# A change to a kernel

A Trainium2 kernel in Tile for eight cores. Each change is traced through the code before it is run; then its result is given, and at the end why.

## The inputs

From the reference program:

~~~python
kernel_name = 'mk_adaln_d1_jaxref_r4_52799d'
~~~

The reference program's inputs, by name, type and shape, before any split over the cores:

~~~text
L0_attn_x: bfloat16 [16, 512, 256]
L0_attn_Wq: bfloat16 [256, 256]
L0_attn_Wk: bfloat16 [256, 256]
L0_attn_Wv: bfloat16 [256, 256]
L0_attn_Wg: bfloat16 [256, 256]
L0_attn_Wgt: bfloat16 [256, 16]
L0_attn_Wo: bfloat16 [256, 256]
L0_ffn_W_r: bfloat16 [256, 256]
L0_ffn_W_k: bfloat16 [256, 256]
L0_ffn_W_v: bfloat16 [256, 256]
L0_ffn_mu_r: bfloat16 [256]
L0_ffn_mu_k: bfloat16 [256]
L0_c: bfloat16 [16, 256]
L0_wmod: bfloat16 [256, 1536]
~~~

## The kernel

This version passes the check below.

~~~python
from contextlib import nullcontext
import ml_dtypes
import numpy as np
import concourse.bass as bass
from concourse import mybir
from concourse.libnrt import (
    TRN2_NUM_CORES_PER_NODE,
    PhysicalAddress,
    get_dma_mask_from_physical,
    logical_to_physical_core_id,
)
F = mybir.ActivationFunctionType
A = mybir.AluOpType
ET = mybir.EngineType
BF = mybir.dt.bfloat16
F32 = mybir.dt.float32
X = mybir.AxisListType.X
BIG = 30000.0
def input_shard_spec():
    eight = ("core_a", "core_b", "hbm")
    return {"L0_attn_x": (eight, None, None), "L0_c": (eight, None)}
def _consts():
    p = np.arange(128)
    same = (p[:, None] // 64) == (p[None, :] // 64)
    k, j = p[:, None] % 64, p[None, :] % 64
    ident = np.eye(128)
    lx = (same & (k > j)) / 16.0
    up = (same & (k <= j)) / 16.0
    i64 = np.arange(64)
    mneg = np.where((p[:, None] % 64) > i64[None, :], -BIG, 0.0)
    t1 = ((p[:, None] % 64) <= i64[None, :]).astype(np.float64)
    hp = np.arange(128)
    bmask = ((p[:, None] // 16) == (hp[None, :] // 16)).astype(np.float64)
    ones = np.ones((128, 8))
    return np.concatenate([ident, lx, up, mneg, t1, bmask, ones], axis=1).astype(ml_dtypes.bfloat16)
def _parity():
    p = np.arange(128)
    odd = (p // 16) % 2
    return np.stack([1 - odd, odd], axis=1).astype(np.float32)
def weave(*streams):
    streams = [[g, n, 0.0, True] for g, n in streams]
    while any(s[3] for s in streams):
        s = min((s for s in streams if s[3]), key=lambda s: s[2])
        s[2] += 1.0 / s[1]
        try:
            next(s[0])
        except StopIteration:
            s[3] = False
def chain(*gens):
    for g in gens:
        yield from g
def run(g):
    for _ in g:
        pass
def kernel(tc, ins, outs):
    nc = tc.nc
    out = outs[0]
    x_d, c_d, wm_d = ins["L0_attn_x"], ins["L0_c"], ins["L0_wmod"]
    cst = _consts()
    cst_d = nc.inline_tensor(cst, name="consts")
    par_d = nc.inline_tensor(_parity(), name="parity")
    NB, T = 2, 512
    NODE = TRN2_NUM_CORES_PER_NODE
    def phys(lg, odd):
        return logical_to_physical_core_id(lg, odd, trn_type="TRN2")
    same = all(phys(g, 0) == phys(g, 1) for g in range(NODE))
    arms = NODE if same else 4 * NODE
    with (
        tc.sbuf_pool(name="const", bufs=1) as cp,
        tc.sbuf_pool(name="work", bufs=2) as wp,
        tc.sbuf_pool(name="small", bufs=3) as sp,
        tc.psum_pool(name="ps", bufs=1) as pp,
    ):
        def ps(shape, dtype=F32, tag="P"):
            return pp.tile(shape, dtype, name="ps" + tag, tag=tag, bufs=4 if tag == "A" else 1)
        recv = [cp.tile([128, 7, 512], BF, name=f"recv{k}") for k in range(4)]
        with tc.collective(replica_groups=[list(range(8))], shared_outs=[r[:] for r in recv], sems=5) as cc:
            xs = [cp.tile([128, 4, 256], BF, name=f"xs{b}") for b in range(NB)]
            cT = cp.tile([128, 2, 2], BF, name="cT")
            cs = cp.tile([128, cst.shape[1]], BF, name="cs")
            par = cp.tile([128, 2], F32, name="par")
            wm = cp.tile([128, 2, 1536], BF, name="wm")
            names = dict(g="L0_attn_Wg", o="L0_attn_Wo", r="L0_ffn_W_r", k="L0_ffn_W_k", v="L0_ffn_W_v", q="L0_attn_Wq")
            w = {n: cp.tile([128, 2, 256], BF, name="w" + n) for n in names}
            wkv = cp.tile([128, 2, 512], BF, name="wkv")
            wgt = cp.tile([128, 2, 16], BF, name="wgt")
            mu = cp.tile([128, 2, 2], BF, name="mu")
            def wload(eng, dst, name):
                eng.dma_start(out=dst, in_=ins[name][:, :].rearrange("(t p) n -> p t n", p=128))
            wmr = wm_d[:, :].rearrange("(t p) n -> p t n", p=128)
            xr = x_d[:, :, :].rearrange("b (t p) d -> b p t d", p=128)
            nc.sync.dma_start(out=xs[0][:, 0:2, :], in_=xr[0, :, 0:2, :])
            for b in range(NB):
                nc.scalar.dma_start(out=cT[:, :, b], in_=c_d[b, :].rearrange("(t p) -> p t", p=128))
            nc.sync.dma_start(out=xs[0][:, 2:4, :], in_=xr[0, :, 2:4, :])
            nc.scalar.dma_start(out=cs[:], in_=cst_d[:, :])
            nc.sync.dma_start(out=wm[:, :, 0:512], in_=wmr[:, :, 0:512])
            nc.sync.dma_start(out=xs[1][:], in_=xr[1])
            wload(nc.sync, wgt[:], "L0_attn_Wgt")
            wload(nc.sync, w["q"][:], names["q"])
            wload(nc.sync, wkv[:, :, 0:256], "L0_attn_Wk")
            wload(nc.sync, wkv[:, :, 256:512], "L0_attn_Wv")
            nc.sync.dma_start(out=par[:], in_=par_d[:, :])
            nc.sync.dma_start(out=wm[:, :, 512:1536], in_=wmr[:, :, 512:1536])
            for n in ("g", "o", "r", "k", "v"):
                wload(nc.sync, w[n][:], names[n])
            for i, n in enumerate(["L0_ffn_mu_r", "L0_ffn_mu_k"]):
                nc.sync.dma_start(out=mu[:, :, i], in_=ins[n][:].rearrange("(t p) -> p t", p=128))
            ident, lx, up = cs[:, 0:128], cs[:, 128:256], cs[:, 256:384]
            mneg, t1 = cs[:, 384:448], cs[:, 448:512]
            bmask, ones = cs[:, 512:640], cs[:, 640:641]
            order = {}
            order["set"] = nc.scalar.preload_act_table_set("natural_log_exp_and_others")
            zer = cp.tile([128, 512], BF, name="zer")
            a0 = [cp.tile([128, 2, 32, 7], F32, name=f"a0_{b}") for b in range(NB)]
            nc.gpsimd.memset(zer[:].bitcast(F32), 0.0)
            for b in range(NB):
                nc.gpsimd.memset(a0[b][:], 0.0)
            eps5 = cp.tile([128, 1], F32, name="eps5")
            nc.vector.memset(eps5[:], 1e-5)
            c40 = cp.tile([128, 1], F32, name="c40")
            nc.vector.memset(c40[:], 40.0)
            def newton(m, n):
                y = sp.tile([128, n], F32, name=f"ny{n}", bufs=4)
                t = sp.tile([128, n], F32, name=f"nt{n}")
                I32 = mybir.dt.int32
                nc.vector.tensor_scalar(y[:].bitcast(I32), m.bitcast(I32), -0.5, 1597463007.0, A.mult, A.add)
                for _ in range(2):
                    nc.vector.tensor_tensor(t[:], y[:], y[:], A.mult)
                    nc.vector.scalar_tensor_tensor(t[:], t[:], -0.5, m, A.mult, A.mult)
                    nc.vector.scalar_tensor_tensor(y[:], t[:], 1.5, y[:], A.add, A.mult)
                return y
            cTf = cT[:].rearrange("p a b -> p (a b)")
            th = sp.tile([128, 4], F32, name="th")
            s2 = sp.tile([128, 2, 2], F32, name="s2")
            sc = cp.tile([128, 2, 2, 2], BF, name="sc")
            modf = cp.tile([128, 6, 2, 2], F32, name="modf")
            def mod_feature(types):
                n = len(types)
                pm = ps([128, n, 2, 4])
                for i, ty in enumerate(types):
                    for ct in range(2):
                        for kt in range(2):
                            nc.tensor.matmul(pm[:, i, ct], wm[:, kt, ty * 256 + ct * 128: ty * 256 + ct * 128 + 128], sc[:, kt].rearrange("p a b -> p (a b)"), start=kt == 0, stop=kt == 1)
                dst = modf[:, types[0]:types[0] + n]
                nc.vector.tensor_reduce(dst.rearrange("p i c b -> p (i c) b"), pm[:].rearrange("p i c (a b) -> p (i c) b a", a=2), X, A.add)
                for ty in (1, 4):
                    if ty in types:
                        nc.vector.tensor_scalar(modf[:, ty], modf[:, ty], 1.0, None, A.add)
            def modulation():
                nc.scalar.activation(th[:], cTf, F.Exp, scale=-1.0)
                nc.vector.tensor_scalar(th[:], th[:], 1.0, None, A.add)
                nc.vector.reciprocal(th[:], th[:])
                nc.vector.tensor_tensor(s2[:].rearrange("p a b -> p (a b)"), th[:], cTf, A.mult)
                nc.vector.tensor_copy(sc[:, :, 0], s2[:])
                nc.vector.tensor_tensor(sc[:, :, 1], s2[:], sc[:, :, 0], A.subtract)
                mod_feature([0, 1])
            def layernorm_tiles(src_tiles, xn, after, norm=None):
                n = len(src_tiles)
                st = sp.tile([128, n, 6], F32, name=f"st{n}")
                mv = sp.tile([128, n, 2], F32, name=f"mv{n}")
                rs = sp.tile([128, n], F32, name=f"rs{n}")
                for t, s in enumerate(src_tiles):
                    with tc.issue_after(order["xn"].ins) if after == "set" and "xn" in order else nullcontext():
                        nc.vector.bn_stats(st[:, t], s)
                    nc.vector.bn_aggr(mv[:, t], st[:, t])
                with tc.issue_after(order[after].ins):
                    nc.scalar.activation(rs[:], mv[:, :, 1], F.Ln, bias=eps5[:, 0:1])
                order["rs"] = nc.scalar.activation(rs[:], rs[:], F.Exp, scale=-0.5)
                for t, s in enumerate(src_tiles if norm is None else norm):
                    order["xn"] = nc.vector.tensor_scalar(xn[:, t], s, mv[:, t, 0:1], rs[:, t:t + 1], A.subtract, A.mult)
            hT = [cp.tile([128, 2, T], BF, name=f"hT{b}") for b in range(NB)]
            lsg = [cp.tile([128, 4, 16], BF, name=f"lsg{b}") for b in range(NB)]
            def ln1(b):
                xn = wp.tile([128, 4, 256], BF, name="xn")
                layernorm_tiles([xs[b][:, t, :] for t in range(4)], xn, "set")
                yield
                pt = ps([128, 2, T], BF, tag="PQ"[b])
                for ct in range(2):
                    for t in range(4):
                        nc.tensor.transpose(pt[:, ct, 128 * t:128 * t + 128], xn[:, t, 128 * ct:128 * ct + 128], ident)
                    if ct:
                        nc.vector.tensor_scalar(hT[b][:, ct], pt[:, ct], modf[:, 1, ct, b:b + 1], modf[:, 0, ct, b:b + 1], A.mult, A.add)
                    else:
                        nc.scalar.activation(hT[b][:, ct], pt[:, ct], F.Identity, bias=modf[:, 0, ct, b:b + 1], scale=modf[:, 1, ct, b:b + 1])
                yield
            def gates(b):
                pz = ps([128, 64], tag="PQ"[b])
                for t in range(4):
                    for ct in range(2):
                        nc.tensor.matmul(pz[:, 16 * t:16 * t + 16], hT[b][:, ct, 128 * t:128 * t + 128], wgt[:, ct], start=ct == 0, stop=ct == 1)
                az = sp.tile([128, 64], F32, name="az")
                zz = sp.tile([128, 64], F32, name="zz")
                nc.scalar.activation(az[:], pz[:], F.Abs)
                nc.vector.tensor_scalar(zz[:], pz[:], 0.0, None, A.min)
                nc.scalar.activation(az[:], az[:], F.Exp, scale=-1.0)
                order["ln", b] = nc.scalar.activation(az[:], az[:], F.Ln, bias=1.0)
                nc.vector.tensor_tensor(lsg[b][:].rearrange("p a b -> p (a b)"), zz[:], az[:], A.subtract)
                yield
            kx = [cp.tile([128, 2, 2, T], BF, name=f"kx{b}") for b in range(NB)]
            qT = [cp.tile([128, 2, T], BF, name=f"qT{b}") for b in range(NB)]
            qd = [cp.tile([128, 2, T], BF, name=f"qd{b}") for b in range(NB)]
            vn = [cp.tile([128, 4, 256], BF, name=f"vn{b}") for b in range(NB)]
            epq = [cp.tile([128, 4], F32, name=f"epq{b}") for b in range(NB)]
            Sx = [cp.tile([128, 2, 7, 128], BF, name=f"Sx{b}") for b in range(NB)]
            mid = {}
            def front_a(b):
                h, lg = hT[b], lsg[b]
                ebc = wp.tile([128, 2, T], BF, name="ebc")
                edk = wp.tile([128, 4, 16], F32, name="edk")
                gx = wp.tile([128, 4, 16, 16], BF, name="gx", bufs=1)
                nc.vector.tensor_copy(gx[:], lg[:].unsqueeze(3).to_broadcast([128, 4, 16, 16]))
                for g in range(2):
                    pq = ps([128, T], tag="A")
                    for ct in range(2):
                        nc.tensor.matmul(pq[:], w["q"][:, ct, 128 * g:128 * g + 128], h[:, ct], start=ct == 0, stop=ct == 1)
                    nc.scalar.activation(qT[b][:, g], pq[:], F.Copy)
                    pk = ps([128, T], tag="A")
                    for ct in range(2):
                        nc.tensor.matmul(pk[:], wkv[:, ct, 128 * g:128 * g + 128], h[:, ct], start=ct == 0, stop=ct == 1)
                    nc.scalar.activation(kx[b][:, 0, g], pk[:], F.Copy, scale=par[:, 0:1])
                    nc.vector.tensor_scalar(kx[b][:, 1, g], pk[:], par[:, 1:2], None, A.mult)
                    yield
                    pe = ps([128, T], tag="A")
                    for t in range(4):
                        nc.tensor.matmul(pe[:, 128 * t:128 * t + 128], gx[:, t, 8 * g:8 * g + 8, :].rearrange("p a b -> p (a b)"), up, start=True, stop=True)
                    nc.scalar.activation(ebc[:, g], pe[:], F.Exp)
                    if g == 0:
                        pd = ps([128, 64], tag="A")
                        nc.tensor.matmul(pd[:], lx, lg[:].rearrange("p a b -> p (a b)"), start=True, stop=True)
                        nc.scalar.activation(edk[:].rearrange("p a b -> p (a b)"), pd[:], F.Exp)
                    yield
                nc.vector.tensor_tensor(qd[b][:], qT[b][:], ebc[:], A.mult)
                kd = wp.tile([128, 4, 256], BF, name="kd")
                ss = sp.tile([128, 2, 4], F32, name="ss")
                junk = sp.tile([128, 256], BF, name="junk", bufs=1)
                vr = wp.tile([128, 4, 256], BF, name="vr")
                for t in range(4):
                    pkv = ps([128, 512], tag="A")
                    for ct in range(2):
                        nc.tensor.matmul(pkv[:], h[:, ct, 128 * t:128 * t + 128], wkv[:, ct], start=ct == 0, stop=ct == 1)
                    for i in range(2):
                        nc.scalar.activation(junk[:], pkv[:, 256 * i:256 * i + 256], F.Square, accum_out=ss[:, i, t:t + 1])
                    nc.vector.tensor_tensor(kd[:, t].rearrange("p (h d) -> p h d", d=16), pkv[:, 0:256].rearrange("p (h d) -> p h d", d=16), edk[:, t].unsqueeze(2).to_broadcast([128, 16, 16]), A.mult)
                    if t % 2:
                        nc.vector.tensor_copy(vr[:, t], pkv[:, 256:512])
                    else:
                        nc.scalar.activation(vr[:, t], pkv[:, 256:512], F.Copy)
                    yield
                mid[b] = ebc, kd, ss, vr
            def front_b(b):
                ebc, kd, ss, vr = mid[b]
                ms = sp.tile([128, 2, 4], F32, name="ms")
                nc.vector.tensor_scalar(ms[:], ss[:], 1.0 / 256.0, 1e-6, A.mult, A.add)
                nc.vector.tensor_tensor(ms[:, 0], ms[:, 0], ms[:, 1], A.mult)
                if b:
                    rk = sp.tile([128, 4], F32, name="rk")
                    with tc.issue_after(order["six"].ins):
                        nc.scalar.activation(rk[:], ms[:, 0], F.Ln)
                    nc.scalar.activation(rk[:], rk[:], F.Exp, scale=-0.5)
                else:
                    rk = newton(ms[:, 0], 4)
                pkvs = [ps([128, 4, 2, 32], tag=tg) for tg in ("PQ" if b else "AO")]
                for t in range(4):
                    nc.vector.tensor_scalar(vn[b][:, t], vr[:, t], rk[:, t:t + 1], None, A.mult)
                    for c in range(2):
                        r = slice(64 * c, 64 * c + 64)
                        for g in range(2):
                            for hp in range(4):
                                h0 = 16 * (8 * g + 2 * hp)
                                nc.tensor.matmul(pkvs[c][32 * hp:32 * hp + 32, t, g], kd[r, t, h0:h0 + 32], vn[b][r, t, h0:h0 + 32], start=True, stop=True, tile_position=(64 * c, 32 * hp))
                yield
                ebn = ebc[:].rearrange("p g (n i) -> p g n i", i=64)
                for g in range(2):
                    nc.vector.tensor_copy(a0[b][:, g, :, 1:7], ebn[:, g, 1:7, 63].unsqueeze(1).to_broadcast([128, 32, 6]))
                kvs = wp.tile([128, 2, 32, 7], F32, name="kvs", bufs=1)
                for c in range(2):
                    n = 4 - c
                    for g in range(2):
                        nc.scalar.activation(kvs[:, g, :, c::2], pkvs[c][:, 0:n, g, :].rearrange("p n e -> p e n"), F.Copy)
                S = wp.tile([128, 2, 32, 7], F32, name="S", bufs=1)
                nc.vector.tensor_tensor_scan(S[:].rearrange("p g e n -> p (g e n)"), a0[b][:].rearrange("p g e n -> p (g e n)"), kvs[:].rearrange("p g e n -> p (g e n)"), 0.0, A.mult, A.add)
                for g in range(2):
                    eng = nc.vector if g == 0 or b == 0 else nc.gpsimd
                    eng.tensor_tensor(
                        Sx[b][:, g].rearrange("p n (a e) -> p n a e", e=32),
                        S[:, g].rearrange("p e n -> p n e").unsqueeze(2).to_broadcast([128, 7, 4, 32]),
                        bmask.rearrange("p (a e) -> p a e", e=32).unsqueeze(1).to_broadcast([128, 7, 4, 32]),
                        A.mult,
                    )
                yield
                sq = wp.tile([128, 2, T], BF, name="sq", bufs=1)
                nc.gpsimd.tensor_tensor(sq[:], qT[b][:], qT[b][:], A.mult)
                pss = ps([128, 4], tag="A")
                for t in range(4):
                    for g in range(2):
                        nc.tensor.matmul(pss[:, t:t + 1], sq[:, g, 128 * t:128 * t + 128], ones, start=g == 0, stop=g == 1)
                nc.vector.tensor_scalar(epq[b][:], pss[:], 16e-6 / 256.0, 16e-12, A.mult, A.add)
                yield
            wob = [cp.tile([128, 2, 256], BF, name=f"wob{b}") for b in range(NB)]
            wvb = [cp.tile([128, 2, 256], BF, name=f"wvb{b}") for b in range(NB)]
            wrk = cp.tile([128, 2, 2, 2, 256], BF, name="wrk")
            def setup():
                mod_feature([2, 3, 4, 5])
                om = sp.tile([128, 2, 2], F32, name="om")
                mf = sp.tile([128, 2, 2], F32, name="mf")
                nc.vector.tensor_scalar(om[:].rearrange("p a b -> p (a b)"), mu[:].rearrange("p a b -> p (a b)"), -1.0, 1.0, A.mult, A.add)
                nc.vector.tensor_copy(mf[:], mu[:])
                yield
                woT = cp.tile([128, 2, 256], BF, name="woT")
                for i, n in enumerate(["r", "k", "o"]):
                    pt = ps([128, 2, 256], BF, tag="PQP"[i])
                    for ct in range(2):
                        for dt in range(2):
                            nc.tensor.transpose(pt[:, ct, 128 * dt:128 * dt + 128], w[n][:, dt, 128 * ct:128 * ct + 128], ident)
                    if i == 2:
                        nc.vector.tensor_copy(woT[:], pt[:])
                    else:
                        for ct in range(2):
                            nc.vector.tensor_scalar(wrk[:, i, 0, ct], pt[:, ct], mf[:, ct, i:i + 1], None, A.mult)
                            nc.vector.tensor_scalar(wrk[:, i, 1, ct], pt[:, ct], om[:, ct, i:i + 1], None, A.mult)
                    yield
                gsl = modf[:, 2::3].rearrange("p i c b -> p i (c b)")
                gs = sp.tile([128, 2, 4], F32, name="gs")
                gm = sp.tile([128, 2, 4], F32, name="gm")
                nc.vector.tensor_scalar(gs[:], gsl, 0.0, 0.5, A.is_ge, A.subtract)
                nc.vector.tensor_tensor(gm[:], gsl, gs[:], A.mult)
                nc.vector.tensor_scalar(gm[:], gm[:], 0.125, 2.0, A.max, A.mult)
                nc.vector.tensor_tensor(gm[:], gm[:], gs[:], A.mult)
                nc.vector.tensor_scalar(gm[:, 1, 0::2], gm[:, 1, 0::2], 2.0, None, A.mult)
                for b in range(NB):
                    for i, dsts, src in ((0, wob, woT), (1, wvb, w["v"])):
                        dg = sp.tile([128, 2, 128], BF, name="dg", bufs=2)
                        for dt in range(2):
                            nc.vector.tensor_scalar(dg[:, dt], ident, gm[:, i, 2 * dt + b:2 * dt + b + 1], None, A.mult)
                        pw = ps([128, 2, 256], tag="PQ"[i])
                        for ct in range(2):
                            for dt in range(2):
                                nc.tensor.matmul(pw[:, ct, 128 * dt:128 * dt + 128], src[:, dt, 128 * ct:128 * ct + 128], dg[:, dt], start=True, stop=True)
                        nc.scalar.activation(dsts[b][:], pw[:], F.Copy)
                        yield
            x1 = [cp.tile([128, 4, 256], BF, name=f"x1_{b}") for b in range(NB)]
            h2T = [cp.tile([128, 2, T + 1], BF, name=f"h2T{b}") for b in range(NB)]
            for b in range(NB):
                nc.vector.memset(h2T[b][:, :, 0:1], 0.0)
            pos, sgs = {}, {}
            Ds = {}
            def decay(b, l):
                Vs = []
                for u in range(2):
                    V = wp.tile([128, 16, 64], BF, name="V", bufs=4)
                    nc.gpsimd.tensor_tensor(V[:], lsg[b][:, 2 * l + u].unsqueeze(2).to_broadcast([128, 16, 64]), t1.unsqueeze(1).to_broadcast([128, 16, 64]), A.mult)
                    Vs.append(V[:].rearrange("p (g k r) i -> p k g r i", g=2, k=4))
                for hp in range(4):
                    pE = ps([128, 2, 4, 64], tag="E")
                    nc.tensor.matmul(pE[:], ident, mneg.unsqueeze(1).to_broadcast([128, 8, 64]), start=True, stop=False)
                    for u in range(2):
                        nc.tensor.matmul(pE[:, u], lx, Vs[u][:, hp], start=False, stop=u == 1)
                    D = cp.tile([128, 2, 2, 2, 64], BF, name=f"D{b}{l}{hp}")
                    nc.scalar.activation(D[:].rearrange("p u g r i -> p (u g r i)"), pE[:].rearrange("p u a i -> p (u a i)"), F.Exp)
                    Ds[b, l, hp] = D
                    yield
            def attend(b, l):
                po = ps([128, 2, 256], tag="O")
                pos[b, l] = po
                fresh = [True, True]
                for u in range(2):
                    for c in range(2):
                        n = 4 * l + 2 * u + c
                        if n > 0:
                            for g in range(2):
                                nc.tensor.matmul(po[64 * c:64 * c + 64, u, 128 * g:128 * g + 128], qd[b][:, g, 64 * n:64 * n + 64], Sx[b][:, g, n - 1], start=fresh[c], stop=False)
                                fresh[c] = False
                yield
                pAs = [ps([128, 2, 2, 2, 64], tag="A") for _ in range(4)]
                for u in range(2):
                    for c in range(2):
                        n = 4 * l + 2 * u + c
                        for g in range(2):
                            for r in range(2):
                                for hp in range(4):
                                    q = slice(32 * hp, 32 * hp + 32)
                                    nc.tensor.matmul(pAs[hp][64 * c:64 * c + 64, u, g, r], kx[b][q, r, g, 64 * n:64 * n + 64], qT[b][q, g, 64 * n:64 * n + 64], start=True, stop=True, tile_position=(32 * hp, 64 * c))
                yield
                for hp in range(4):
                    AT = wp.tile([128, 2, 2, 2, 64], BF, name="AT", bufs=3)
                    nc.vector.tensor_tensor(AT[:], pAs[hp][:], Ds[b, l, hp][:], A.mult)
                    for u in range(2):
                        for g in range(2):
                            for r in range(2):
                                hd = 8 * g + 2 * hp + r
                                for c in range(2):
                                    q = slice(64 * c, 64 * c + 64)
                                    nc.tensor.matmul(po[q, u, 16 * hd:16 * hd + 16], AT[q, u, g, r], vn[b][q, 2 * l + u, 16 * hd:16 * hd + 16], start=False, stop=hp == 3 and u == 1 and g == 1 and r == 1, tile_position=(64 * c, 64 * c))
                    yield
            def gate(b, l):
                pg = ps([128, 2, 256], tag="Q" if l else "P")
                for u in range(2):
                    t = 2 * l + u
                    for ct in range(2):
                        nc.tensor.matmul(pg[:, u], hT[b][:, ct, 128 * t:128 * t + 128], w["g"][:, ct], start=ct == 0, stop=ct == 1)
                tg = wp.tile([128, 512], BF, name="tg")
                sg = cp.tile([128, 512], BF, name=f"sg{b}{l}")
                sgs[b, l] = sg
                pgf = pg[:].rearrange("p c f -> p (c f)")
                with tc.issue_after(order["ln", 1].ins):
                    order["tanh"] = nc.scalar.activation(tg[:], pgf, F.Tanh, scale=0.5)
                nc.vector.scalar_tensor_tensor(sg[:], tg[:], 1.0, pgf, A.add, A.mult)
                yield
            rsos = {}
            def pre(b, l):
                po, sg = pos[b, l], sgs[b, l]
                osq = wp.tile([128, 512], BF, name="osq")
                nc.scalar.activation(osq[:], po[:].rearrange("p c f -> p (c f)"), F.Square)
                y0 = wp.tile([128, 512], BF, name="y0", bufs=4)
                nc.vector.tensor_tensor(y0[:], po[:].rearrange("p c f -> p (c f)"), sg[:], A.mult)
                so = sp.tile([128, 2, 16], F32, name="so")
                nc.vector.tensor_reduce(so[:].rearrange("p c h -> p (c h)"), osq[:].rearrange("p (a e) -> p a e", e=16), X, A.add)
                so2 = sp.tile([128, 2, 16], F32, name="so2")
                nc.vector.scalar_tensor_tensor(so2[:], so[:], 1.0 / 16.0, epq[b][:, 2 * l:2 * l + 2].unsqueeze(2).to_broadcast([128, 2, 16]), A.mult, A.add)
                so2f = so2[:].rearrange("p c h -> p (c h)")
                rso = sp.tile([128, 32], F32, name="rso", bufs=4)
                with tc.issue_after(order["six"].ins):
                    nc.scalar.activation(rso[:], so2f, F.Ln)
                nc.scalar.activation(rso[:], rso[:], F.Exp, scale=-0.5)
                rsos[b, l] = y0, rso
                yield
            def post(b, l):
                main = "PQ"[l]
                side = "A" if b and l else "E"
                y0, rso = rsos[b, l]
                y = wp.tile([128, 2, 256], BF, name="y")
                eng = nc.vector if b else nc.gpsimd
                eng.tensor_tensor(y[:].rearrange("p c (h e) -> p (c h) e", e=16), y0[:].rearrange("p (a e) -> p a e", e=16), rso[:].unsqueeze(2).to_broadcast([128, 32, 16]), A.mult)
                pt = ps([128, 2, 2, 128], BF, tag=main)
                for ct in range(2):
                    for u in range(2):
                        nc.tensor.transpose(pt[:, ct, u], y[:, u, 128 * ct:128 * ct + 128], ident)
                yT = wp.tile([128, 2, 2, 128], BF, name="yT")
                nc.scalar.activation(yT[:], pt[:], F.Copy)
                px = ps([128, 2, 256], tag="A" if b else main)
                nc.tensor.matmul(px[:], ident, xs[b][:, 2 * l:2 * l + 2], start=True, stop=False)
                for u in range(2):
                    for ct in range(2):
                        nc.tensor.matmul(px[:, u], yT[:, ct, u], wob[b][:, ct], start=False, stop=u == 1 and ct == 1)
                nc.scalar.activation(x1[b][:, 2 * l:2 * l + 2], px[:], F.Copy)
                yield
                xn2 = wp.tile([128, 2, 256], BF, name="xn2")
                layernorm_tiles([px[:, u] for u in range(2)], xn2, "six", norm=[x1[b][:, 2 * l + u] for u in range(2)])
                pt2 = ps([128, 2, 2, 128], BF, tag=main)
                for ct in range(2):
                    for u in range(2):
                        nc.tensor.transpose(pt2[:, ct, u], xn2[:, u, 128 * ct:128 * ct + 128], ident)
                    hd, hs = h2T[b][:, ct, 1 + 256 * l:257 + 256 * l], pt2[:, ct].rearrange("p u i -> p (u i)")
                    if b and ct:
                        nc.vector.tensor_scalar(hd, hs, modf[:, 4, ct, b:b + 1], modf[:, 3, ct, b:b + 1], A.mult, A.add)
                    else:
                        nc.scalar.activation(hd, hs, F.Identity, bias=modf[:, 3, ct, b:b + 1], scale=modf[:, 4, ct, b:b + 1])
                yield
                h2 = h2T[b]
                pK = ps([128, 2, 256], tag=main)
                for dt in range(2):
                    k = 0
                    for sft in range(2):
                        for ct in range(2):
                            o = 1 - sft + 256 * l
                            nc.tensor.matmul(pK[:, dt], wrk[:, 1, sft, ct, 128 * dt:128 * dt + 128], h2[:, ct, o:o + 256], start=k == 0, stop=k == 3)
                            k += 1
                kr = wp.tile([128, 2, 256], BF, name="kr")
                nc.scalar.activation(kr[:], pK[:], F.Relu)
                ka = wp.tile([128, 2, 256], BF, name="ka")
                (nc.vector if b else nc.gpsimd).tensor_tensor(ka[:], kr[:], kr[:], A.mult)
                pR = ps([128, 2, 256], tag=side)
                for u in range(2):
                    k = 0
                    for sft in range(2):
                        for ct in range(2):
                            o = 1 - sft + 256 * l + 128 * u
                            nc.tensor.matmul(pR[:, u], h2[:, ct, o:o + 128], wrk[:, 0, sft, ct], start=k == 0, stop=k == 3)
                            k += 1
                rt = wp.tile([128, 512], BF, name="rt")
                if b:
                    with tc.issue_after(order["tset"].ins):
                        nc.scalar.activation(rt[:], pR[:].rearrange("p u f -> p (u f)"), F.Tanh, scale=0.5)
                    yield
                    yield from finish(b, l, ka, rt)
                    return
                re = wp.tile([128, 512], F32, name="re")
                nc.scalar.activation(re[:], pR[:].rearrange("p u f -> p (u f)"), F.Relu, bias=c40[:, 0:1])
                nc.scalar.activation(re[:], re[:], F.Exp, scale=-1.0, bias=c40[:, 0:1])
                nc.scalar.activation(re[:], re[:], F.Ln, bias=1.0)
                nc.scalar.activation(rt[:], re[:], F.Exp, scale=-1.0)
                yield
                yield from finish(b, l, ka, rt)
            def finish(b, l, ka, rt):
                pV = ps([128, 2, 256], tag="PQ"[l])
                for u in range(2):
                    for dt in range(2):
                        nc.tensor.matmul(pV[:, u], ka[:, dt, 128 * u:128 * u + 128], wvb[b][:, dt], start=dt == 0, stop=dt == 1)
                f1 = wp.tile([128, 2, 256], BF, name="f1")
                ob = wp.tile([128, 2, 256], BF, name="ob", bufs=4)
                obs[b, l] = ob
                nxt = None
                parts = [slice(0, 1), slice(1, 2)] if b and l else [slice(0, 2)]
                for us in parts:
                    rts = rt[:].rearrange("p (u f) -> p u f", f=256)[:, us]
                    with tc.issue_after(nxt.ins) if nxt is not None else nullcontext():
                      if b:
                        nc.vector.scalar_tensor_tensor(f1[:, us], rts, 1.0, pV[:, us], A.add, A.mult)
                      else:
                        nc.vector.tensor_tensor(f1[:, us], pV[:, us], rts, A.mult)
                    nxt = nc.vector.tensor_tensor(ob[:, us], f1[:, us], x1[b][:, 2 * l + us.start:2 * l + us.stop], A.add)
                for us in parts:
                    send(b, l, ob, us)
                yield
            obs = {}
            def send(b, l, ob, us):
                k = 2 * b + l
                fs = slice(256 * us.start, 256 * us.stop)
                for arm in tc.SwitchCoreId([ET.Pool], n=arms):
                    odd = arm.node_id_4 & 1
                    r = arm.logical % 8
                    root = phys(arm.logical - r, odd)
                    if r:
                        pa = PhysicalAddress.from_phys(root)
                        cc.remote_dma(recv[k][:, r - 1, fs], ob[:, us].rearrange("p u f -> p (u f)"), remote_sem=cc.sems[k + us.start], pid=pa.pnc, routing_id=pa.rid, dma_engine_mask=get_dma_mask_from_physical(arm.pa.phys, root))
            def collect(b, l):
                k = 2 * b + l
                rows = out[:, :, :].rearrange("(s b) t d -> b t s d", b=2)
                for arm in tc.SwitchCoreId([ET.Pool, ET.SP] + ([ET.Activation] if b and l else []), n=arms):
                    odd = arm.node_id_4 & 1
                    base = arm.logical - arm.logical % 8
                    if arm.logical == base:
                        root = phys(base, odd)
                        total = sum(bin(get_dma_mask_from_physical(phys(base + s, odd), root)).count("1") for s in range(1, 8))
                        eng = nc.scalar if b and l else nc.sync
                        eng.dma_start(out=out[b, 256 * l:256 * l + 256, :].rearrange("(u p) d -> p u d", p=128), in_=obs[b, l][:])
                        cc.wait_entry_barrier(synchronizes=[recv[k][:]])
                        for u in range(2):
                            if u == 0:
                                cc.wait_inc(cc.sems[k], total, acquire=[recv[k][:, :, 0:256 if b and l else 512]])
                            elif b and l:
                                cc.wait_inc(cc.sems[k + 1], total, acquire=[recv[k][:, :, 256:512]])
                            t0 = 256 * l + 128 * u
                            eng.dma_start(out=rows[b, t0:t0 + 128, 1:8, :], in_=recv[k][:, :, 256 * u:256 * u + 256])
            g0 = ln1(0)
            next(g0)
            modulation()
            run(g0)
            run(gates(0))
            run(ln1(1))
            run(gates(1))
            weave((front_a(0), 8), (chain(decay(0, 0), decay(0, 1)), 8))
            run(front_a(1))
            weave((front_b(0), 2), (chain(gate(0, 0), gate(0, 1)), 2))
            run(attend(0, 0))
            weave((setup(), 8), (chain(gate(1, 0), gate(1, 1)), 2))
            with tc.issue_after(order["tanh"].ins):
                order["six"] = nc.scalar.preload_act_table_set("natural_log_exp_and_others")
            run(pre(0, 0))
            run(decay(1, 0))
            run(front_b(1))
            run(decay(1, 1))
            run(attend(0, 1))
            run(pre(0, 1))
            weave((post(0, 0), 5), (post(0, 1), 5), (chain(attend(1, 0), pre(1, 0), attend(1, 1), pre(1, 1)), 14))
            collect(0, 0)
            collect(0, 1)
            pa, pb = post(1, 0), post(1, 1)
            for g in (pa, pb):
                next(g)
                next(g)
            with tc.issue_after(order["rs"].ins):
                order["tset"] = nc.scalar.preload_act_table_set("exp_and_others")
            run(pa)
            run(pb)
            collect(1, 0)
            collect(1, 1)
~~~

## The check

Each version is built for the chip and then run in the instruction-level simulator with its race detector on. The run must end, and the outputs must be finite and agree with the reference within bounds. A version can fail by a data race, a semaphore race, a deadlock, NaN or inf, wrong values, a read of memory that it has not written, or a refusal by the build. The simulator fills memory that was never written with NaN and refuses most reads of bytes that still belong to an earlier tile. Tile gives a tile its slot at its first write; tiles of one tag take their slots in the order in which the code first writes them, while other ready work may be reordered; a deadlock over slots is found when the kernel is built. The race detector takes semaphore waits and drains, with what follows from them, as order. Queue order serves between TensorE's matmuls and transposes, except in the row-tile case below; on another engine it does not order a compute instruction's write after an earlier compute instruction's read, whatever the distance. It also counts as data races, when nothing orders them, two engines on one PSUM bank and 32-partition quadrant, reads included; two matmuls from different row tiles of one tiling mode into one bank and quadrant; and two Pool instructions in which different Q7 cores both read or both write the same 16 partitions, the cores being counted from each operand's start partition. A wait on an engine's compute instruction covers its earlier compute instructions. Most reads of SBUF or PSUM bytes last written under another tensor's name are refused, padding included.

## Change 1, to the kernel above

~~~diff
--- before.py
+++ after.py
@@ -29,10 +29,8 @@
     i64 = np.arange(64)
     mneg = np.where((p[:, None] % 64) > i64[None, :], -BIG, 0.0)
     t1 = ((p[:, None] % 64) <= i64[None, :]).astype(np.float64)
-    hp = np.arange(128)
-    bmask = ((p[:, None] // 16) == (hp[None, :] // 16)).astype(np.float64)
     ones = np.ones((128, 8))
-    return np.concatenate([ident, lx, up, mneg, t1, bmask, ones], axis=1).astype(ml_dtypes.bfloat16)
+    return np.concatenate([ident, lx, up, mneg, t1, ones], axis=1).astype(ml_dtypes.bfloat16)
 def _parity():
     p = np.arange(128)
     odd = (p // 16) % 2
@@ -108,7 +106,7 @@
                 nc.sync.dma_start(out=mu[:, :, i], in_=ins[n][:].rearrange("(t p) -> p t", p=128))
             ident, lx, up = cs[:, 0:128], cs[:, 128:256], cs[:, 256:384]
             mneg, t1 = cs[:, 384:448], cs[:, 448:512]
-            bmask, ones = cs[:, 512:640], cs[:, 640:641]
+            ones = cs[:, 512:513]
             order = {}
             order["set"] = nc.scalar.preload_act_table_set("natural_log_exp_and_others")
             zer = cp.tile([128, 512], BF, name="zer")
@@ -202,7 +200,7 @@
             qd = [cp.tile([128, 2, T], BF, name=f"qd{b}") for b in range(NB)]
             vn = [cp.tile([128, 4, 256], BF, name=f"vn{b}") for b in range(NB)]
             epq = [cp.tile([128, 4], F32, name=f"epq{b}") for b in range(NB)]
-            Sx = [cp.tile([128, 2, 7, 128], BF, name=f"Sx{b}") for b in range(NB)]
+            Sx = [cp.tile([128, 2, 32, 7], BF, name=f"Sx{b}") for b in range(NB)]
             mid = {}
             def front_a(b):
                 h, lg = hT[b], lsg[b]
@@ -276,18 +274,11 @@
                 kvs = wp.tile([128, 2, 32, 7], F32, name="kvs", bufs=1)
                 for c in range(2):
                     n = 4 - c
-                    for g in range(2):
-                        nc.scalar.activation(kvs[:, g, :, c::2], pkvs[c][:, 0:n, g, :].rearrange("p n e -> p e n"), F.Copy)
-                S = wp.tile([128, 2, 32, 7], F32, name="S", bufs=1)
+                    for r in range(2):
+                        es = slice(16 * r, 16 * r + 16)
+                        nc.scalar.activation(kvs[:, :, es, c::2], pkvs[c][:, 0:n, :, es].rearrange("p n g e -> p g e n"), F.Copy, scale=par[:, r:r + 1])
+                S = Sx[b]
                 nc.vector.tensor_tensor_scan(S[:].rearrange("p g e n -> p (g e n)"), a0[b][:].rearrange("p g e n -> p (g e n)"), kvs[:].rearrange("p g e n -> p (g e n)"), 0.0, A.mult, A.add)
-                for g in range(2):
-                    eng = nc.vector if g == 0 or b == 0 else nc.gpsimd
-                    eng.tensor_tensor(
-                        Sx[b][:, g].rearrange("p n (a e) -> p n a e", e=32),
-                        S[:, g].rearrange("p e n -> p n e").unsqueeze(2).to_broadcast([128, 7, 4, 32]),
-                        bmask.rearrange("p (a e) -> p a e", e=32).unsqueeze(1).to_broadcast([128, 7, 4, 32]),
-                        A.mult,
-                    )
                 yield
                 sq = wp.tile([128, 2, T], BF, name="sq", bufs=1)
                 nc.gpsimd.tensor_tensor(sq[:], qT[b][:], qT[b][:], A.mult)
@@ -363,14 +354,15 @@
             def attend(b, l):
                 po = ps([128, 2, 256], tag="O")
                 pos[b, l] = po
-                fresh = [True, True]
+                nc.tensor.matmul(po[:, 0, 0:32], zer[:, 0:128], zer[:, 0:32], start=True, stop=False)
                 for u in range(2):
                     for c in range(2):
                         n = 4 * l + 2 * u + c
                         if n > 0:
                             for g in range(2):
-                                nc.tensor.matmul(po[64 * c:64 * c + 64, u, 128 * g:128 * g + 128], qd[b][:, g, 64 * n:64 * n + 64], Sx[b][:, g, n - 1], start=fresh[c], stop=False)
-                                fresh[c] = False
+                                for a in range(4):
+                                    q = slice(32 * a, 32 * a + 32)
+                                    nc.tensor.matmul(po[64 * c:64 * c + 64, u, 128 * g + 32 * a:128 * g + 32 * a + 32], qd[b][q, g, 64 * n:64 * n + 64], Sx[b][q, g, :, n - 1], start=False, stop=False, tile_position=(32 * a, 64 * c))
                 yield
                 pAs = [ps([128, 2, 2, 2, 64], tag="A") for _ in range(4)]
                 for u in range(2):
~~~

### Trace

1. The diff by hunk.
   - `_consts`: drops `bmask`; `ones` moves up.
   - `cs` slices: `ones = cs[:, 512:513]`, `bmask` gone.
   - `Sx[b]`: shape goes from `[128, 2, 7, 128]` to `[128, 2, 32, 7]`, BF, pool `const`.
   - `front_b`: `kvs` is filled by four activations scaled by `par[:, r:r + 1]`; the scan writes `Sx[b]` directly; the tile `S` and the mask multiplies (one on Pool for b=1, g=1) go.
   - `attend`: `fresh` goes; a zero matmul opens the `po` bank (tag "O"); each full 128-row matmul becomes four 32-row matmuls with `tile_position=(32 * a, 64 * c)`.

2. Constants. Widths are now 128+128+128+64+64+8 = 520. `ident` 0, `lx` 128, `up` 256, `mneg` 384, `t1` 448, `ones` 512. `cs` takes `cst.shape[1]`, so the DMA shape follows. `bmask` had its only use in the removed multiply. The slices agree.

3. `kvs` shapes. For c=0, `c::2` of 7 picks n = 0, 2, 4, 6 and `pkvs[0][:, 0:4, :, es]` rearranges to [128, 2, 16, 4]. For c=1 it picks 1, 3, 5 with `0:3`, giving [128, 2, 16, 3]. With r = 0, 1 the e range 0..31 is covered, so all 448 fp32 per partition are written before the scan. The source is PSUM read by ScalarE, fp32, with three free dims. `par` is F32 `[128, 2]`, loaded by DMA, and is already used as a scale in `front_a`. Legal.

4. Is the mask the same as before? Row p of a `pkvs` tile is 32·hp + (0..31), and the matmul takes `h0 = 16 * (8 * g + 2 * hp)` for both operands, so the row head is (p//16)%2 and the column head is e//16. The old `bmask` kept p//16 == column//16 over 128 columns; folded to 32 columns that is (p//16)%2 == e//16. `par[:, 0]` is 1 on even 16-groups and scales e 0..15; `par[:, 1]` scales e 16..31. Masking before a scan that is linear per row and column gives the same zeros. Values agree.

5. The scan. Its output is now BF of 448 elements, with fp32 inputs `a0` and `kvs`. The old code rounded S to bf16 at the multiply into `Sx`. The Trainium skill states that VectorE computes in FP32 internally, so the state rounds only at the write; whether the builder objects to a bf16 scan output is not shown by the printed lines. The n=0 slot of `a0` remains zero, so each e row restarts. Every byte of `Sx[b]` is written under its own name before `attend` reads it, and Tile orders VectorE to TensorE.

6. Removed block. The Pool multiply for b=1 goes with its dependencies; the remaining Pool op writes `sq`, which does not touch `Sx`. `S` no longer takes a work slot. Nothing else waited on it.

7. The opening matmul: `po[:, 0, 0:32]` from `zer[:, 0:128]` and `zer[:, 0:32]`, start=True. `po` is 2·256·4 = 2048 bytes, one bank. Does the clear cover what follows? M = 128, so all four quadrants of the whole bank have their written-bits cleared; columns 0..31 get zero with the bit set. Later matmuls with start=False overwrite where clear and add where set. For l=0, n=0 has no state matmul, so the AT matmuls first write u=0, c=0 there: columns 0..31 add to 0, the others overwrite. The contents come out correct. `zer` is memset by Pool under its own name through a bitcast. The bits are sound.

8. The four-way split, by values. For a=1, q = 32..63; the contraction over those rows uses `qd[b][32:64, g, ...]` and `Sx[b][32:64, g, :, n - 1]` (32 elements, step 7), with output columns 128g+32..128g+63. The old matrix was block-diagonal over 128 rows, with column block a nonzero only in rows 32a..32a+31. So the sum is equal. Start partitions 32a match row tile 32a, and output partition 64c matches column tile 64c. Shape K=32, M=64, as in the `pAs` matmuls. Legal and numerically right.

9. The split, by PSUM access. First trip, l=0: u=0, c=0 skipped; u=0, c=1, n=1, g=0. a=0 writes `po[64:128, 0, 0:32]` from row tile 0; a=1 writes `po[64:128, 0, 32:64]` from row tile 32; a=2 and a=3 follow from 64 and 96. All four have one tiling mode (32 rows by 64 columns), one bank and quadrants 2 and 3. Do disjoint columns excuse it? The Trainium skill's PSUM page says different row tiles may not access one bank at the same time, that software must keep them apart, and that a collision goes by bank and quadrant, not by address. The check likewise counts two matmuls from different row tiles of one tiling mode into one bank and quadrant as a race when nothing orders them.

10. Does anything order a=0 before a=1? Both are TensorE instructions with queue order only; neither reads the other's output, and no engine stands between them. Tile's guarding excludes this case: it gives TensorE pairs queue order only. A middle trip, l=0, u=1, c=0, n=2, repeats it on quadrants 0 and 1; the last, l=1, u=1, c=1, n=7, repeats it on 2 and 3. The condition is met in every call.

11. Contrast with the neighbours. `pAs[hp]` gives each row tile 32·hp its own tile of tag "A", so four banks. The AT matmuls use (0, 0) and (64, 64), each row tile on its own quadrants. The old state matmul used all 128 rows, hence one row tile. Only the new state matmuls put several row tiles of one tiling mode into one bank and quadrant.

12. Weighing. Masking, indices, written-bits and initialisation hold. The bf16 scan output is an open point at the build, with no line against it. The unordered row-tile writes into `po` occur on every schedule, from the first `attend(0, 0)`. The forecast is a data race of the PSUM bank kind.

Verdict before the run: it fails with a data race (chance of passing: 4 in 100).

### Result

The version failed with a data race.

~~~text
concourse.bass_interp.WorkerRaceCondition: Worker process crashed during simulation: 1 (exit code 1), 2 (exit code 1), 3 (exit code 1), 4 (exit code 1), 5 (exit code 1), 6 (exit code 1), 7 (exit code 1), 8 (exit code 1)
Worker 1 raised bass_rust.PsumBankConflict: PSUM bank conflict (core 0): PE WRITE(psO_613) and the earlier PE WRITE(psO_613) both use PSUM bank 7, partitions 64-95, and nothing orders them: the earlier instruction is PE instruction #576 and engine PE is only synchronized with PE instructions through #476. PSUM collision: two Tensor Engine matmuls from different row tiles (stationary operands at SBUF partitions 0 and 32, tiling mode 32x64) write the same PSUM bank quadrant (partitions 64-127 and 64-127) without ordering. The PE array runs different row tiles of one tiling mode concurrently; on  [cut]
Prior Instruction I-615 :  PE Matmult wait:S[DVE_88]>=108 out=[dt.float32@psO_613_set+32768:[[512, 64], [1, 32]]] in=[dt.bfloat16@Sx0_177_set:[[448, 32], [7, 32]], dt.bfloat16@qd0_171_set+64:[[1024, 32], [1, 64]]] start_tensor_calc=False stop_tensor_calc=False tile_size=(32, 64) tile_position=(0, 64) ldweights=False  layer=timed_kernel
Current Instruction I-616 :  PE Matmult out=[dt.float32@psO_613_set+32800:[[512, 64], [1, 32]]] in=[dt.bfloat16@Sx0_177_set+14336:[[448, 32], [7, 32]], dt.bfloat16@qd0_171_set+32832:[[1024, 32], [1, 64]]] start_tensor_calc=False stop_tensor_calc=False tile_size=(32, 64) tile_position=(32, 64) ldweights=False  layer=timed_kernel
Prior Instruction Traceback:
File "kernel.py", line 548, in kernel
run(attend(0, 0))
File "kernel.py", line 51, in run
for _ in g:
File "kernel.py", line 365, in attend
nc.tensor.matmul(po[64 * c:64 * c + 64, u, 128 * g + 32 * a:128 * g + 32 * a + 32], qd[b][q, g, 64 * n:64 * n + 64], Sx[b][q, g,
~~~

## Trying a fix

Steps 9 and 10 found this fault: I-615 and I-616 are the a=0 and a=1 matmuls into psO_613, bank 7, from row tiles 0 and 32. A repair can supply one row tile per state product; all eight banks being taken, block-diagonal storage of `Sx` does so.

~~~diff
--- before.py
+++ after.py
@@ -201,5 +201,7 @@
             vn = [cp.tile([128, 4, 256], BF, name=f"vn{b}") for b in range(NB)]
             epq = [cp.tile([128, 4], F32, name=f"epq{b}") for b in range(NB)]
-            Sx = [cp.tile([128, 2, 32, 7], BF, name=f"Sx{b}") for b in range(NB)]
+            Sx = [cp.tile([128, 4, 2, 32, 7], BF, name=f"Sx{b}") for b in range(NB)]
+            for b in range(NB):
+                nc.gpsimd.memset(Sx[b][:], 0.0)
             mid = {}
             def front_a(b):
@@ -278,6 +280,7 @@
                         es = slice(16 * r, 16 * r + 16)
                         nc.scalar.activation(kvs[:, :, es, c::2], pkvs[c][:, 0:n, :, es].rearrange("p n g e -> p g e n"), F.Copy, scale=par[:, r:r + 1])
-                S = Sx[b]
-                nc.vector.tensor_tensor_scan(S[:].rearrange("p g e n -> p (g e n)"), a0[b][:].rearrange("p g e n -> p (g e n)"), kvs[:].rearrange("p g e n -> p (g e n)"), 0.0, A.mult, A.add)
+                for a in range(4):
+                    q = slice(32 * a, 32 * a + 32)
+                    nc.vector.tensor_tensor_scan(Sx[b][q, a].rearrange("p g e n -> p (g e n)"), a0[b][q].rearrange("p g e n -> p (g e n)"), kvs[q].rearrange("p g e n -> p (g e n)"), 0.0, A.mult, A.add)
                 yield
                 sq = wp.tile([128, 2, T], BF, name="sq", bufs=1)
@@ -361,7 +364,5 @@
                         if n > 0:
                             for g in range(2):
-                                for a in range(4):
-                                    q = slice(32 * a, 32 * a + 32)
-                                    nc.tensor.matmul(po[64 * c:64 * c + 64, u, 128 * g + 32 * a:128 * g + 32 * a + 32], qd[b][q, g, 64 * n:64 * n + 64], Sx[b][q, g, :, n - 1], start=False, stop=False, tile_position=(32 * a, 64 * c))
+                                nc.tensor.matmul(po[64 * c:64 * c + 64, u, 128 * g:128 * g + 128].rearrange("p (a e) -> p a e", e=32), qd[b][:, g, 64 * n:64 * n + 64], Sx[b][:, :, g, :, n - 1], start=False, stop=False)
                 yield
                 pAs = [ps([128, 2, 2, 2, 64], tag="A") for _ in range(4)]
~~~

Each state product now contracts all 128 rows, so `po` sees one row tile there, as in the kernel before the change. The four scans write the diagonal blocks and the memset supplies the zeros beside them. `Sx[b]` takes 3584 bytes per partition, its old size. The risks are the two-step moving pattern and scans on 32 partitions at the build, and a further fault behind the first; the indices and the written-bits hold, so passing is likely. Chance of passing: 86 in 100.

The patched version stopped with an error in the simulator.

~~~text
concourse.bass_interp.WorkerFailure: Worker process crashed during simulation: 1 (exit code 1), 2 (exit code 1), 3 (exit code 1), 4 (exit code 1), 5 (exit code 1), 6 (exit code 1), 7 (exit code 1), 8 (exit code 1)
Worker 1 raised RuntimeError: I-620: start=False matmul into psO_618 accumulates into some of its elements and overwrites others (their has_written bits differ): an earlier matmul of the group wrote a different footprint
(The other workers' errors are in this exception's `raised`, and on stderr.)
~~~

### A second try, on top of the first

The row-tile conflict is gone; the first patch fell short, because it widened the state matmul against an opening it left narrow. In `attend`, the opening matmul clears the bits of psO_618's bank and sets those of `po[:, 0, 0:32]`. In the first call, u=0, c=1, g=0 is likely I-620: its `start=False` write covers columns 0 to 127, of which 32 have the bit set and 96 have it clear, so one instruction would both add and overwrite. The four 32-column pieces never mixed the two. A repair can give every `start=False` matmul into `po` uniform bits. With one row tile per product, the opening line has lost its use and is the fault; the first full-width product of each column half can start its own group, as `fresh` did. The 16-column AT writes then meet uniform bits.

~~~diff
--- before.py
+++ after.py
@@ -358,5 +358,5 @@
                 po = ps([128, 2, 256], tag="O")
                 pos[b, l] = po
-                nc.tensor.matmul(po[:, 0, 0:32], zer[:, 0:128], zer[:, 0:32], start=True, stop=False)
+                fresh = [True, True]
                 for u in range(2):
                     for c in range(2):
@@ -364,5 +364,6 @@
                         if n > 0:
                             for g in range(2):
-                                nc.tensor.matmul(po[64 * c:64 * c + 64, u, 128 * g:128 * g + 128].rearrange("p (a e) -> p a e", e=32), qd[b][:, g, 64 * n:64 * n + 64], Sx[b][:, :, g, :, n - 1], start=False, stop=False)
+                                nc.tensor.matmul(po[64 * c:64 * c + 64, u, 128 * g:128 * g + 128].rearrange("p (a e) -> p a e", e=32), qd[b][:, g, 64 * n:64 * n + 64], Sx[b][:, :, g, :, n - 1], start=fresh[c], stop=False)
+                                fresh[c] = False
                 yield
                 pAs = [ps([128, 2, 2, 2, 64], tag="A") for _ in range(4)]
~~~

The writes into `po` now have the footprints, order and flags of the kernel before the change: c=0 starts quadrants 0 and 1, c=1 starts 2 and 3, and each later state product meets clear bits. For l=0, the columns of u=0, c=0 stay clear until the AT matmuls write them. The remaining risk is in values, since the block-diagonal `Sx` and its bf16 scans have not yet been compared with the reference; their indices agree. Chance of passing: 92 in 100.

The patched version passed the check.

The pass confirms both repairs together. It also compares the outputs with the `par` mask and the bf16 scans into `Sx` in use; the patched version was not run on a chip. The patch cures the row-tile fault and puts no wait between the matmuls; the scans do follow the new memset of `Sx`. It gives up the four-way split, the opening matmul, the compact `Sx` and the single scan, and keeps the mask in `kvs`. The first try's statement that the written-bits hold was false under the check: the second run refused them. `zer` is again unread.

## Why change 1 failed

The deciding rule stands in the message and on the Trainium skill's PSUM page: different row tiles of one tiling mode must not write one bank and quadrant without ordering, disjoint columns included. Tile leaves TensorE pairs to queue order.

The original `attend` contracted all 128 rows of `qd` and `Sx`, so its state matmuls were one row tile. A chip is harmed too: the same page measured error 1004 for such writes at four or more fp32 columns, and these have 32.

The second fault has another rule: in this kernel the simulator refuses a `start=False` matmul whose output elements differ in their written-bits. The same page describes adding or overwriting element by element, so that refusal is no sign of wrong values on a chip, and the second patch answers a rule of the simulator. Before the change, `fresh` opened each 64-partition half of `po` with a product 128 columns wide, and every later write met uniform bits.

The trace in hindsight. The forecast was right, and steps 9 and 10 decided it. The runs settle two points that the trace left to argument: step 5's doubt about a bf16 scan output, which the builder accepted and whose values passed, and step 4's parity scaling through `par`, which the patched version keeps. Step 7 judged the opening matmul together with the narrow products of its own version. Its finding did not carry over to full-width products, and the patched version drops the opening. Step 8's block-diagonal reading is what the patched version stores in `Sx`.

To carry over. When a full-height matmul is split into several `tile_position` row tiles, check that different row tiles of one tiling mode write different PSUM banks or quadrants, or that a wait or an explicit drain orders them; disjoint columns of one bank do not separate them, and TensorE queue order does not either. When the width of a `start=False` matmul changes, check again that all its elements have the same written-bit, since in this kernel the simulator refused a mixture.
